# A change to a kernel

A Trainium2 kernel in Tile for eight cores. Each change is traced through the code before it is run; then its result is given, and at the end why.

## The inputs

From the reference program:

~~~python
kernel_name = 'mk_sandwich_d1_jaxref_r4_d23767'
_drawn_inputs = setup_float32
def setup_float32(seed: int=0):
    np.random.seed(seed)
    _w = jnp.asarray
    def _L0_attn_setup():
        import jax, jax.numpy as jnp
        import numpy as np
        def log_g(x):
            return jnp.where(x >= 0, jnp.log(jax.nn.relu(x) + 0.5), -jax.nn.softplus(-x))
        key = jax.random.key(0)
        k1, k2, k3 = jax.random.split(key, 3)
        B, S, D = (4, 1024, 512)
        D_INNER = int(D * 1.5)
        x = jax.random.normal(k1, (B, S, D), dtype=jnp.float32)
        w_hg = jax.random.normal(k2, (D, 2 * D_INNER), dtype=jnp.float32) * D ** (-0.5)
        w_out = jax.random.normal(k3, (D_INNER, D), dtype=jnp.float32) * D_INNER ** (-0.5)
        return {'x': x, 'w_hg': w_hg, 'w_out': w_out}
    _L0_attn_in = _L0_attn_setup()
    def _L0_ffn_setup():
        import jax, jax.numpy as jnp
        import numpy as np
        NUM_EXPERTS = 8
        TOP_K = 2
        EMB = 512
        MLP = 1024
        B, S = (4, 256)
        key = jax.random.key(0)
        ks = jax.random.split(key, 5)
        scale_x = 1.0
        return {'x': jax.random.normal(ks[0], (B, S, EMB), dtype=jnp.float32), 'gate_kernel': jax.random.normal(ks[1], (EMB, NUM_EXPERTS), dtype=jnp.float32) / np.sqrt(EMB), 'w0_kernel': jax.random.normal(ks[2], (NUM_EXPERTS, EMB, MLP), dtype=jnp.float32) / np.sqrt(EMB), 'w1_kernel': jax.random.normal(ks[3], (NUM_EXPERTS, EMB, MLP), dtype=jnp.float32) / np.sqrt(EMB), 'wo_kernel': jax.random.normal(ks[4], (NUM_EXPERTS, MLP, EMB), dtype=jnp.float32) / np.sqrt(MLP)}
    _L0_ffn_in = _L0_ffn_setup()
    _d = {'L0_attn_x': _L0_attn_in['x'], 'L0_attn_w_hg': _L0_attn_in['w_hg'], 'L0_attn_w_out': _L0_attn_in['w_out'], 'L0_ffn_gate_kernel': _L0_ffn_in['gate_kernel'], 'L0_ffn_w0_kernel': _L0_ffn_in['w0_kernel'], 'L0_ffn_w1_kernel': _L0_ffn_in['w1_kernel'], 'L0_ffn_wo_kernel': _L0_ffn_in['wo_kernel']}
    _x0 = _d['L0_attn_x']
    _d['L0_attn_x'] = jax.random.normal(jax.random.fold_in(jax.random.key(0), 1), (2, 1024, 512), dtype=_x0.dtype)
    del _x0
    return _d
def setup_float32(seed=0):
    import zlib
    import numpy as np
    out = dict(_drawn_inputs(seed))
    spreads = {}
    factors = {}
    for name, (base, spread) in spreads.items():
        noise = np.random.default_rng([zlib.crc32(name.encode()), seed]).standard_normal(out[name].shape)
        drawn = base * np.exp(spread * noise) if base else spread * noise
        out[name] = jnp.asarray(drawn.astype(out[name].dtype))
    for name, factor in factors.items():
        out[name] = (out[name] * factor).astype(out[name].dtype)
    return out
def setup_inputs():
    return {k: jnp.asarray(v).astype(jnp.bfloat16) for k, v in setup_float32(0).items()}
~~~

## The kernel

This version passes the check below.

~~~python
import numpy as np
from concourse import dve_ops, mybir
import concourse.bass as bass
from concourse.libnrt import PhysicalAddress, get_dma_mask_from_physical, logical_to_physical_core_id
BF = mybir.dt.bfloat16
F16 = mybir.dt.float16
F32 = mybir.dt.float32
I32 = mybir.dt.int32
U32 = mybir.dt.uint32
ALU = mybir.AluOpType
ACT = mybir.ActivationFunctionType
ET = mybir.EngineType
RG = [list(range(8))]
EPS = 1e-5
DEPTH = 4
NE = 4
W = 512
BIG = 3.38e38
LOADS = (9, 20)
YW = 768
def input_shard_spec():
    return {
        "L0_attn_x": ("core_a", ("core_b", "hbm"), None),
        "L0_ffn_w0_kernel": ("hbm", None, None),
        "L0_ffn_w1_kernel": ("hbm", None, None),
        "L0_ffn_wo_kernel": ("hbm", None, None),
    }
def kernel(tc, ins, outs):
    nc = tc.nc
    pe = nc.tensor
    x_in = ins["L0_attn_x"]
    whg_in = ins["L0_attn_w_hg"]
    wout_in = ins["L0_attn_w_out"]
    g_in = ins["L0_ffn_gate_kernel"]
    w0_in, w1_in, wo_in = ins["L0_ffn_w0_kernel"], ins["L0_ffn_w1_kernel"], ins["L0_ffn_wo_kernel"]
    out = outs[0]
    ctab = np.zeros((8, 20), np.float32)
    for c in range(8):
        for s in range(8):
            m = 1.0 if (s // 4 == c // 4 and s % 4 < c % 4) else 0.0
            ctab[c, s] = m
            ctab[c, 8 + s] = 1.0 - m
        ctab[c, 16:20] = NE * (c % 2) + np.arange(NE)
    ctab_t = nc.inline_tensor(ctab, name="ctab")
    sb_cm = tc.sbuf_pool(name="sb", bufs=1)
    sb = sb_cm.__enter__()
    at_cm = tc.sbuf_pool(name="at", bufs=1)
    ps_cm = tc.psum_pool(name="ps", bufs=1)
    ps = ps_cm.__enter__()
    at = at_cm.__enter__()
    chain = []
    def load(dst, src):
        d = nc.sync.dma_start(out=dst, in_=src)
        if len(chain) >= DEPTH:
            tc.add_manual_dep(d.ins, chain[-DEPTH].ins.name, mybir.DependencyInfo(mybir.DependencyClass.Sync, mybir.DependencyReason.DATA), reason="pace")
        chain.append(d)
    x_sb = sb.tile([128, 2, 512], BF, name="x_sb")
    nc.sync.dma_start(out=x_sb[:, 0], in_=x_in[0, 0:128])
    nc.scalar.dma_start(out=x_sb[:, 1], in_=x_in[0, 128:256])
    whg = at.tile([128, 4, 1536], BF, name="whg")
    whg_v = whg_in.rearrange("(k p) e -> p k e", p=128)
    for lo in (0, 384):
        nc.sync.dma_start(out=whg[:, :, lo:lo + 384], in_=whg_v[:, :, lo:lo + 384])
        nc.sync.dma_start(out=whg[:, :, 768 + lo:1152 + lo], in_=whg_v[:, :, 768 + lo:1152 + lo])
    wout = at.tile([128, 6, 512], BF, name="wout")
    nc.sync.dma_start(out=wout[:], in_=wout_in.rearrange("(k p) d -> p k d", p=128))
    gk = sb.tile([128, 4, 8], BF, name="gk")
    nc.sync.dma_start(out=gk[:], in_=g_in.rearrange("(k p) e -> p k e", p=128))
    pid = nc.sync.partition_id()
    cm = sb.tile([128, 20], F32, name="cm")
    nc.sync.dma_start(out=cm[:], in_=ctab_t[bass.ds(pid, 1), :].to_broadcast([128, 20]))
    wts, walls, pieces = [], [], []
    for e in range(NE):
        wall = sb.tile([128, 24, 512], BF, name=f"wall_{e}")
        walls.append(wall)
        w0 = wall[:, 0:8].rearrange("p (k a) m -> p k (a m)", a=2)
        w1 = wall[:, 8:16].rearrange("p (k a) m -> p k (a m)", a=2)
        wo = wall[:, 16:24]
        for dst, srcw in ((w0, w0_in[e]), (w1, w1_in[e]), (wo, wo_in[e])):
            n = dst.shape[1]
            sv = srcw.rearrange("(k p) m -> p k m", p=128)
            for q in range(4):
                pieces.append((dst[:, q * n // 4:(q + 1) * n // 4], sv[:, q * n // 4:(q + 1) * n // 4]))
        wts.append((w0, w1, wo))
    def load_weights(lo, hi, after=None):
        for i in range(lo, hi):
            load(*pieces[i])
            if after is not None:
                tc.add_manual_dep(chain[-1].ins, after.ins.name, mybir.DependencyInfo(mybir.DependencyClass.Sync, mybir.DependencyReason.DATA), reason="pace")
    load_weights(0, LOADS[0])
    hb = [ps.tile([128, 512], F32, name=f"hb{i}") for i in range(4)]
    yb = [ps.tile([128, 512], F32, name=f"yb{i}") for i in range(2)]
    G = ps.tile([128, 512], F32, name="G")
    CP = ps.tile([128, 512], F32, name="CP")
    H0 = CP[:].bitcast(F16)[:, 0:512].rearrange("p (a b) -> p a b", a=4)
    H = [H0, yb[1][:].bitcast(F16)[:, 0:512].rearrange("p (a b) -> p a b", a=4)]
    zb = sb.tile([128, 512], BF, name="zb")
    nc.vector.memset(zb[:], 0.0)
    def warm(n, rhs):
        for _ in range(n):
            pe.matmul(hb[3][:, 0:rhs.shape[1]], zb[:, 0:128], rhs, start=True, stop=True, skip_group_check=True)
    for z in (G, CP):
        pe.matmul(z[:], zb[:, 0:128], zb[:], start=True, stop=True, skip_group_check=True)
    warm(7, zb[:])
    tiny = sb.tile([128, 1], F32, name="tiny")
    nc.vector.memset(tiny[:], 0.0)
    epst = sb.tile([128, 1], F32, name="epst")
    nc.vector.memset(epst[:], EPS)
    nc.scalar.activation(tiny[:], tiny[:], ACT.Sqrt)
    ebase = sb.tile([128, 4], F32, name="ebase")
    nc.vector.memset(ebase[:], float(np.e))
    cx = sb.tile([128, 2, 5], F32, name="cx")
    c0 = sb.tile([128, 2, 5], F32, name="c0")
    nc.vector.memset(c0[:], 1.0)
    nc.vector.memset(c0[:, :, 0:1], 0.0)
    nc.vector.memset(cx[:], 0.0)
    mone = sb.tile([128, 4], F32, name="mone")
    nc.vector.memset(mone[:], -1.0)
    zeros = sb.tile([128, 256], F32, name="zeros")
    nc.vector.memset(zeros[:], 0.0)
    onesf = sb.tile([128, 9], F32, name="onesf")
    nc.vector.memset(onesf[:], 1.0)
    ones16 = sb.tile([128, 128], F16, name="ones16")
    nc.gpsimd.memset(ones16[:], 1.0)
    id16 = sb.tile([128, 128], F16, name="id16")
    nc.gpsimd.affine_select(out=id16[:], in_=ones16[:], pattern=[[-1, 128]], compare_op=ALU.is_equal, fill=0.0, base=0, channel_multiplier=1)
    ones = sb.tile([128, 128], BF, name="ones")
    nc.gpsimd.memset(ones[:], 1.0)
    tri = sb.tile([128, 128], BF, name="tri")
    nc.gpsimd.affine_select(out=tri[:], in_=ones[:], pattern=[[1, 128]], compare_op=ALU.is_gt, fill=0.0, base=0, channel_multiplier=-1)
    idb = sb.tile([128, 128], BF, name="idb")
    nc.gpsimd.affine_select(out=idb[:], in_=ones[:], pattern=[[-1, 128]], compare_op=ALU.is_equal, fill=0.0, base=0, channel_multiplier=1)
    def std(mv, nm):
        sd = sb.tile([128, 1], F32, name=f"sd_{nm}")
        nc.scalar.activation(sd[:], mv[:, 1:2], ACT.Sqrt, bias=epst[:])
        return sd
    def recip(sd, nm):
        rs = sb.tile([128, 1], F32, name=f"rs_{nm}")
        nc.vector.reciprocal(rs[:], sd[:])
        return rs
    def table(func, after):
        return nc.scalar.activation(tiny[:], after, func, scale=0.0, bias=epst[:])
    x1s = sb.tile([128, 2, 512], F32, name="x1s")
    x2n = sb.tile([128, 2, 512], F16, name="x2n")
    xpe = sb.tile([128, 2, 512], F16, name="xpe")
    ypo = sb.tile([128, 2, 512], BF, name="ypo")
    ype = sb.tile([128, 2, 512], BF, name="ype")
    xo = sb.tile([128, 2, 512], BF, name="xo")
    every = walls[0][:, 0:16].rearrange("p (r t) d -> p r t d", t=2)
    recv = sb.tile([48, 256], F16, name="recv")
    lgm = sb.tile([128, 2, 8], F32, name="lgm")
    lgo = sb.tile([128, 2, 8], F32, name="lgo")
    shift = sb.tile([128, 2], F32, name="shift")
    posm = sb.tile([128, 4, NE], F32, name="posm")
    w12 = sb.tile([128, 4, 2], F32, name="w12")
    slot = sb.tile([128, 4, 2], F32, name="slot")
    cnt_i = sb.tile([1, 16], I32, name="cnt_i")
    off_i = sb.tile([1, 16], I32, name="off_i")
    yp = [[sb.tile([128, 2, YW], BF, name=f"yp{h}{i}") for i in range(2)] for h in range(2)]
    mkz = sb.tile([128, 8, NE], BF, name="mkz")
    nc.vector.memset(mkz[:], 0.0)
    sA = sb.tile([128, 6, 9], F32, name="sA")
    sH = sb.tile([128, 6, 9], F32, name="sH")
    nc.vector.memset(sA[:], 0.0)
    nc.vector.memset(sH[:], 0.0)
    def to_pair(cc, dst, srcap, sem):
        for arm in tc.SwitchCoreId([ET.Pool], n=128):
            pa = PhysicalAddress.from_phys(arm.pa.phys ^ 1)
            cc.remote_dma(dst, srcap, remote_sem=sem, pid=pa.pnc, routing_id=pa.rid, dma_engine_mask=0xFFFF)
        cc.wait_inc(sem, 16, acquire=[dst])
    cc_cm = tc.collective(replica_groups=RG, shared_outs=[recv[:], xpe[:], lgo[:]], sems=3)
    cc = cc_cm.__enter__()
    xnT = at.tile([128, 4, 256], F16, name="xnT")
    mvs, sds = [], []
    for t in range(2):
        st = sb.tile([128, 6], F32, name=f"st_x{t}")
        mv = sb.tile([128, 2], F32, name=f"mv_x{t}")
        nc.vector.bn_stats(st[:], x_sb[:, t])
        nc.vector.bn_aggr(mv[:], st[:])
        mvs.append(mv)
        sds.append(std(mv, f"x{t}"))
    table(ACT.Sigmoid, sds[1][:])
    for t in range(2):
        mv, rs = mvs[t], recip(sds[t], f"x{t}")
        xn = sb.tile([128, 512], F16, name=f"xn{t}")
        nc.vector.tensor_scalar(out=xn[:], in0=x_sb[:, t], scalar1=mv[:, 0:1], scalar2=rs[:], op0=ALU.subtract, op1=ALU.mult)
        for k in range(4):
            pe.transpose(H[t][:, k], xn[:, k * 128:(k + 1) * 128], id16[:])
        (nc.scalar.copy if t == 0 else nc.vector.tensor_copy)(xnT[:, :, t * 128:(t + 1) * 128], H[t])
    hl = at.tile([128, 6, 256], F16, name="hl")
    Ac = at.tile([128, 6, 256], F16, name="Ac")
    with tc.sbuf_pool(name="sc", bufs=3) as sc:
        A_, S_, V_ = {}, {}, {}
        def scanA(j):
            nc.vector.tensor_tensor_scan(out=Ac[:, j], data0=A_[j][:], data1=zeros[:], initial=1.0, op0=ALU.mult, op1=ALU.add)
        def scanH(j):
            nc.vector.tensor_tensor_scan(out=hl[:, j], data0=A_[j][:], data1=V_[j][:], initial=0.0, op0=ALU.mult, op1=ALU.add)
        def gv(j):
            hg, sg, g = S_[j]
            if j in VEC:
                nc.vector.scalar_tensor_tensor(out=g[:], in0=hg[:, 0], scalar=0.5, in1=sg[:, 0], op0=ALU.add, op1=ALU.max)
            v = sc.tile([128, 256], F32, name="v")
            nc.gpsimd.tensor_tensor(out=v[:], in0=g[:], in1=sg[:, 1], op=ALU.mult)
            V_[j] = v
        VEC = (0, 4, 5)
        order = {0: ["A0", "g0"], 1: ["A1", "h0"], 2: ["A2", "h1"], 3: ["A3", "h2"], 4: ["g4", "A4"], 5: ["g5", "h3", "A5", "h4", "h5"]}
        with tc.manual_schedule(engines={ET.DVE}):
            for j in range(6):
                hg = hb[j % 4][:].rearrange("p (s c) -> p s c", s=2)
                for s in range(2):
                    for k in range(4):
                        pe.matmul(hg[:, s], whg[:, k, s * 768 + j * 128:s * 768 + (j + 1) * 128], xnT[:, k], start=(k == 0), stop=(k == 3), skip_group_check=True)
                a = sc.tile([128, 256], F32, name="a", bufs=6)
                nc.scalar.activation(a[:], hg[:, 1], ACT.Sigmoid, scale=-1.0)
                A_[j] = a
                sg = sc.tile([128, 2, 256], F32, name="sg")
                g = sc.tile([128, 256], F32, name="g")
                S_[j] = (hg, sg, g)
                if j not in VEC:
                    rl = sc.tile([128, 256], F32, name="rl")
                    ng = sc.tile([128, 256], F32, name="ng")
                    nc.scalar.activation(ng[:], hg[:, 0], ACT.Relu, scale=-1.0)
                    nc.scalar.activation(rl[:], hg[:, 0], ACT.Relu)
                    nc.scalar.activation(sg[:, 1], hg[:, 1], ACT.Sigmoid)
                    nc.scalar.activation(sg[:, 0], ng[:], ACT.Sigmoid, scale=-1.0)
                    nc.gpsimd.tensor_tensor(out=g[:], in0=rl[:], in1=sg[:, 0], op=ALU.add)
                    gv(j)
                else:
                    last_a = nc.scalar.activation(sg[:], hg, ACT.Sigmoid)
                for op in order[j]:
                    {"A": scanA, "h": scanH, "g": gv}[op[0]](int(op[1]))
    pe.transpose(H0[0:6, 0], Ac[:, :, 255], id16[:])
    pe.transpose(H0[0:6, 1], hl[:, :, 255], id16[:])
    endsT = sb.tile([6, 256], F16, name="endsT")
    ecp = nc.vector.tensor_copy(endsT[:], H0[0:6, 0:2].rearrange("p a b -> p (a b)"))
    warm(12, hl[:, 5])
    inc = cc.remote_dma_broadcast_einops(recv[:], endsT[:], remote_sem=cc.sems[0], repeat="R p f -> S (R p) f")
    cc.wait_inc(cc.sems[0], inc, acquire=[recv[:]])
    def later(ins_):
        tc.add_manual_dep(ins_.ins, ecp.ins.name, mybir.DependencyInfo(mybir.DependencyClass.Sync, mybir.DependencyReason.DATA), reason="idle time")
    iota1 = sb.tile([128, 512], F16, name="iota1")
    later(nc.gpsimd.iota(iota1[:], pattern=[[1, 512]], base=1, channel_multiplier=0, allow_small_or_imprecise_dtypes=True))
    sp = table(ACT.Sqrt, sds[1][:])
    tc.add_manual_dep(sp.ins, last_a.ins.name, mybir.DependencyInfo(mybir.DependencyClass.Sync, mybir.DependencyReason.DATA), reason="table")
    for q in range(4):
        yz = nc.scalar.copy(yp[q // 2][q % 2][:].rearrange("p d s -> p (d s)").rearrange("p (a b) -> p a b", b=512), zb[:].unsqueeze(1).to_broadcast([128, 3, 512]))
        tc.add_manual_dep(yz.ins, last_a.ins.name, mybir.DependencyInfo(mybir.DependencyClass.Sync, mybir.DependencyReason.DATA), reason="idle time")
    for t in range(2):
        for j in range(6):
            pe.matmul(yb[t][:], hl[:, j, t * 128:(t + 1) * 128], wout[:, j], start=(j == 0), stop=False, skip_group_check=True)
    for i in range(2):
        pe.transpose(H0[:, i, 0:48], recv[:, i * 128:(i + 1) * 128], id16[0:48, 0:48])
    for _ in range(4):
        pe.matmul(hb[3][:], recv[:, 0:128], zb[0:48, :], start=True, stop=True, skip_group_check=True)
    rv = [H0[:, i, 0:48].rearrange("p (r i) -> p i r", r=8) for i in range(2)]
    cm_m = cm[:, 0:8].unsqueeze(1).to_broadcast([128, 6, 8])
    cm_n = cm[:, 8:16].unsqueeze(1).to_broadcast([128, 6, 8])
    nc.vector.tensor_tensor(out=sA[:, :, 1:9], in0=rv[0], in1=cm_n, op=ALU.max)
    nc.vector.tensor_tensor(out=sH[:, :, 1:9], in0=rv[1], in1=cm_m, op=ALU.mult)
    hin = sb.tile([128, 6, 9], F32, name="hin")
    hs = nc.vector.tensor_tensor_scan(out=hin[:].rearrange("p a b -> p (a b)"), data0=sA[:].rearrange("p a b -> p (a b)"), data1=sH[:].rearrange("p a b -> p (a b)"), initial=0.0, op0=ALU.mult, op1=ALU.add)
    load_weights(LOADS[0], LOADS[1], hs)
    Ah = at.tile([128, 6, 256], F16, name="Ah")
    for j in range(6):
        if True:
            nc.vector.tensor_scalar(out=Ah[:, j], in0=Ac[:, j], scalar1=hin[:, j, 8:9], scalar2=None, op0=ALU.mult)
    for t in range(2):
        for j in range(6):
            pe.matmul(yb[t][:], Ah[:, j, t * 128:(t + 1) * 128], wout[:, j], start=False, stop=(j == 5), skip_group_check=True)
    warm(14, Ah[:, 5])
    x2T = at.tile([128, 2, 4, 128], F16, name="x2T")
    TB = [z[:].bitcast(F16)[:, 0:256].rearrange("p (a b) -> p a b", a=2) for z in (CP, G, hb[0], hb[1])]
    def tpose(t, h):
        for k in range(2):
            pe.transpose(TB[2 * t + h][:, k], x2n[:, t, (2 * h + k) * 128:(2 * h + k + 1) * 128], id16[:])
        (nc.scalar.copy if h == 0 else nc.vector.tensor_copy)(x2T[:, t, 2 * h:2 * h + 2], TB[2 * t + h])
    def logits(t):
        lp = (hb[2], yb[0])[t][:, 0:8]
        for k in range(4):
            pe.matmul(lp, x2T[:, t, k], gk[:, k], start=(k == 0), stop=(k == 3), skip_group_check=True)
        nc.scalar.copy(lgm[:, t], lp)
    def bn(t, srcap, nm):
        st = sb.tile([128, 6], F32, name=f"st_{nm}{t}")
        nc.vector.bn_stats(st[:], srcap)
        return st
    def ag(t, st, nm):
        mv = sb.tile([128, 2], F32, name=f"mv_{nm}{t}")
        nc.vector.bn_aggr(mv[:], st[:])
        return mv, std(mv, f"{nm}{t}")
    def resid(t, rs):
        nc.vector.scalar_tensor_tensor(out=x1s[:, t], in0=yb[t][:], scalar=rs[:], in1=x_sb[:, t], op0=ALU.mult, op1=ALU.add)
    def norm(t, mv2, rs2):
        nc.vector.tensor_scalar(out=x2n[:, t], in0=x1s[:, t], scalar1=mv2[:, 0:1], scalar2=rs2[:], op0=ALU.subtract, op1=ALU.mult)
    with tc.manual_schedule(engines={ET.DVE}):
        mo0, so0 = ag(0, bn(0, yb[0][:], "o"), "o")
        ro0 = recip(so0, "o0")
        resid(0, ro0)
        mo1, so1 = ag(1, bn(1, yb[1][:], "o"), "o")
        by0 = bn(0, x1s[:, 0], "y")
        ro1 = recip(so1, "o1")
        my0, sy0 = ag(0, by0, "y")
        resid(1, ro1)
        ry0 = recip(sy0, "y0")
        by1 = bn(1, x1s[:, 1], "y")
        norm(0, my0, ry0)
        my1, sy1 = ag(1, by1, "y")
        ry1 = recip(sy1, "y1")
        norm(1, my1, ry1)
        h0, h1 = (mo0, ro0), (mo1, ro1)
    table(ACT.Silu, ry1[:])
    to_pair(cc, xpe[:], x2n[:], cc.sems[1])
    for t, hh in ((0, h0), (1, h1)):
        nc.gpsimd.tensor_tensor(out=shift[:, t:t + 1], in0=hh[0][:, 0:1], in1=hh[1][:], op=ALU.mult)
    with tc.manual_schedule(engines={ET.PE}):
        for t in range(2):
            for h in range(2):
                tpose(t, h)
        for t in range(2):
            logits(t)
    to_pair(cc, lgo[:], lgm[:], cc.sems[2])
    mx = sb.tile([128, 4, 8], F32, name="mx")
    ix = sb.tile([128, 4, 8], U32, name="ix")
    for t in range(4):
        lg = (lgm if t < 2 else lgo)[:, t % 2]
        mxi = nc.vector.max(mx[:, t], lg)
        nc.vector.max_index(ix[:, t], mx[:, t], lg)
    load_weights(LOADS[1], 12 * NE, mxi)
    dd = sb.tile([128, 4], F32, name="dd")
    nc.gpsimd.tensor_tensor(out=dd[:], in0=mx[:, :, 1], in1=mx[:, :, 0], op=ALU.subtract)
    nc.gpsimd.tensor_tensor(out=dd[:], in0=ebase[:], in1=dd[:], op=ALU.pow)
    den = sb.tile([128, 4], F32, name="den")
    nc.gpsimd.tensor_scalar(out=den[:], in0=dd[:], scalar1=1.0, scalar2=None, op0=ALU.add)
    nc.gpsimd.tensor_tensor(out=w12[:, :, 0], in0=den[:], in1=mone[:], op=ALU.pow)
    nc.gpsimd.tensor_tensor(out=w12[:, :, 1], in0=dd[:], in1=w12[:, :, 0], op=ALU.mult)
    mjj = sb.tile([128, 4, 2, NE], BF, name="mjj")
    nc.vector.tensor_tensor(out=mjj[:], in0=cm[:, 16:20].unsqueeze(1).unsqueeze(1).to_broadcast([128, 4, 2, NE]), in1=ix[:, :, 0:2].unsqueeze(3).to_broadcast([128, 4, 2, NE]), op=ALU.is_equal)
    mk = mkz[:, 4:8]
    nc.vector.tensor_tensor(out=mk, in0=mjj[:, :, 0], in1=mjj[:, :, 1], op=ALU.add)
    rp = G[:, 32:56].rearrange("p (t e) -> p t e", t=6)
    for s_ in range(1, 5):
        pe.matmul(rp[:, 0:5], ones[:], mkz[:, 4 - s_:9 - s_], start=(s_ == 1), stop=False, skip_group_check=True)
    pe.matmul(rp[:, 0:4], tri[:], mk, start=False, stop=True, skip_group_check=True)
    for i in range(2):
        pe.matmul(rp[:, 5], ones[:], mk[:, i], start=(i == 0), stop=(i == 1), skip_group_check=True)
    for _ in range(1):
        pe.matmul(hb[3][0:32, :], mkz[:].rearrange("p a b -> p (a b)"), zb[:], start=True, stop=True, skip_group_check=True)
    nc.vector.scalar_tensor_tensor(out=posm[:], in0=rp[:, 0:4], scalar=1.0, in1=mk, op0=ALU.add, op1=ALU.mult)
    nc.vector.tensor_scalar(out=cnt_i[:, 0:4], in0=rp[0:1, 4], scalar1=1.0, scalar2=None, op0=ALU.max)
    rsb = sb.tile([128, 6, NE], F32, name="rsb")
    nc.vector.tensor_copy(rsb[:], rp)
    xt = [x2n[:, 0], x2n[:, 1], xpe[:, 0], xpe[:, 1]]
    cc_cm.__exit__(None, None, None)
    at_cm.__exit__(None, None, None)
    ff_cm = tc.sbuf_pool(name="ff", bufs=2)
    ff = ff_cm.__enter__()
    srs = {}
    def shapes(eng, first, cols, n, top, nm):
        regs = [eng.alloc_register(f"{nm}{i}") for i in range(n)]
        eng.load(regs, cnt_i[0:1, cols:cols + n])
        rs_ = [eng.shape_register(first + i) for i in range(n)]
        cs = [eng.snap(r, donate=True, min_val=1, max_val=top) for r in regs]
        for i in range(0, n, 4):
            eng.move_shape(rs_[i:i + 4], [[(1, c), (1, 1), (1, 1), (1, 1)] for c in cs[i:i + 4]])
        for i, sr in enumerate(rs_):
            srs[eng, first + i] = sr
    def dyn(eng, i, ap):
        return ap.shape_from_register(srs[eng, i])
    shapes(pe, 0, 0, 1, W, "cntp")
    shapes(nc.scalar, 0, 0, 4, W, "cnta")
    aux = [yb[0], yb[1], G, CP]
    axn = [0]
    lb = hb
    lbn = [0]
    def onehot(e, t, P):
        o, i = P[t][:], iota1[:]
        if e > 0:
            o, i = dyn(nc.vector, e, o), dyn(nc.vector, e, i)
        nc.vector.tensor_scalar(out=o, in0=i, scalar1=posm[:, t, e:e + 1], scalar2=None, op0=ALU.is_equal)
    def onehots():
        return [ff.tile([128, W], BF, name=f"P{t}") for t in range(4)]
    def bank():
        axn[0] += 1
        return aux[axn[0] % 4]
    def gather(e, P, d, xg):
        z = bank()
        for t in range(4):
            pe.matmul(dyn(pe, e, z[:]), xt[t][:, d * 128:(d + 1) * 128], dyn(pe, e, P[t][:]), start=(t == 0), stop=(t == 3), skip_group_check=True)
        def evac():
            if d % 2 == 0:
                nc.scalar.activation(dyn(nc.scalar, e, xg[:, d]), dyn(nc.scalar, e, z[:]), ACT.Copy)
            else:
                nc.vector.tensor_copy(dyn(nc.vector, e, xg[:, d]), dyn(nc.vector, e, z[:]))
        return evac
    muls = []
    pend = []
    def flush():
        for f in pend:
            f()
        pend.clear()
    def L1(e, xg, fill):
        w0, w1, _ = wts[e]
        hT = ff.tile([128, 8, W], BF, name="hT")
        for m in range(8):
            h = [lb[lbn[0] % 4], lb[(lbn[0] + 1) % 4]]
            lbn[0] += 2
            for s, wt in ((0, w0), (1, w1)):
                for k in range(4):
                    pe.matmul(dyn(pe, e, h[s][:]), wt[:, k, m * 128:(m + 1) * 128], dyn(pe, e, xg[:, k]), start=(k == 0), stop=(k == 3), skip_group_check=True)
            sl_ = ff.tile([128, W], BF, name="sl", bufs=3)
            nc.scalar.activation(dyn(nc.scalar, e, sl_[:]), dyn(nc.scalar, e, h[0][:]), ACT.Silu)
            mul = nc.vector.custom_op(dve_ops.TENSOR_MUL_SAT, out=dyn(nc.vector, e, hT[:, m]), in0=dyn(nc.vector, e, sl_[:]), in1=dyn(nc.vector, e, h[1][:]), s0=BIG, s1=-BIG)
            muls.append(mul)
            flush()
            for f in fill.get(m, ()):
                r_ = f()
                if r_ is not None:
                    pend.append(r_)
        return hT
    def L2(e, hT, d):
        wo = wts[e][2]
        z = bank()
        for k in range(8):
            pe.matmul(dyn(pe, e, z[:]), wo[:, k, d * 128:(d + 1) * 128], dyn(pe, e, hT[:, k]), start=(k == 0), stop=(k == 7), skip_group_check=True)
        def evac(regions=(1, 0)):
            cp, off = (nc.scalar.copy, offa) if d % 2 == 0 else (nc.vector.tensor_copy, offv)
            if 1 in regions:
                cp(yp[1][d % 2][:, d // 2, bass.ds(off[4 + e], 256)], z[:, bass.ds(off[8 + e], 256)])
            if 0 in regions:
                cp(yp[0][d % 2][:, d // 2, bass.ds(off[e], 256)], z[:, 0:256])
        return evac
    P0 = onehots()
    for t in range(4):
        onehot(0, t, P0)
    shapes(nc.vector, 0, 0, 4, W, "cntv")
    xgs = [ff.tile([128, 4, W], BF, name="xg", bufs=4) for _ in range(4)]
    g0 = [bank() for _ in range(4)]
    for t in range(4):
        for d in range(4):
            pe.matmul(dyn(pe, 0, g0[d][:]), xt[t][:, d * 128:(d + 1) * 128], dyn(pe, 0, P0[t][:]), start=(t == 0), stop=(t == 3), skip_group_check=True)
    for d in range(4):
        nc.scalar.activation(dyn(nc.scalar, 0, xgs[0][:, d]), dyn(nc.scalar, 0, g0[d][:]), ACT.Copy)
    incl = sb.tile([128, 2, 5], F32, name="incl")
    def prep_offsets():
        nc.vector.tensor_copy(cx[:, 0, 1:5], rsb[:, 5])
        nc.vector.tensor_tensor(out=cx[:, 1, 1:5], in0=rsb[:, 4], in1=rsb[:, 5], op=ALU.subtract)
        nc.vector.tensor_tensor_scan(out=incl[:].rearrange("p a b -> p (a b)"), data0=c0[:].rearrange("p a b -> p (a b)"), data1=cx[:].rearrange("p a b -> p (a b)"), initial=0.0, op0=ALU.mult, op1=ALU.add)
        nc.vector.tensor_copy(off_i[:, 0:8].rearrange("p (a b) -> p a b", a=2), incl[0:1, :, 0:4])
        nc.vector.tensor_copy(off_i[:, 8:12], rsb[0:1, 5])
        fl = sb.tile([1, 2], F32, name="fl")
        nc.vector.tensor_tensor(out=fl[:, 0:1], in0=incl[0:1, 0, 4:5], in1=incl[0:1, 1, 4:5], op=ALU.max)
        nc.vector.tensor_scalar(out=fl[:, 1:2], in0=fl[:, 0:1], scalar1=384.0, scalar2=511.0, op0=ALU.is_gt, op1=ALU.mult)
        nc.vector.tensor_scalar(out=cnt_i[:, 4:5], in0=fl[:, 1:2], scalar1=1.0, scalar2=None, op0=ALU.add)
        nc.vector.tensor_scalar(out=cnt_i[:, 5:6], in0=fl[:, 1:2], scalar1=127.0 / 511.0, scalar2=1.0, op0=ALU.mult, op1=ALU.add)
    def prep_slots():
        gs = sb.tile([128, 4, NE], F32, name="gs")
        nc.vector.scalar_tensor_tensor(out=gs[:, 0:2], in0=rsb[:, 0:2], scalar=1.0, in1=incl[:, 0, 0:4].unsqueeze(1).to_broadcast([128, 2, NE]), op0=ALU.add, op1=ALU.add)
        bB = sb.tile([128, NE], F32, name="bB")
        nc.vector.tensor_tensor(out=bB[:], in0=incl[:, 1, 0:4], in1=rsb[:, 5], op=ALU.subtract)
        nc.vector.scalar_tensor_tensor(out=gs[:, 2:4], in0=rsb[:, 2:4], scalar=1.0, in1=bB[:].unsqueeze(1).to_broadcast([128, 2, NE]), op0=ALU.add, op1=ALU.add)
        gm = sb.tile([128, 4, 2, NE], F32, name="gm")
        nc.vector.tensor_tensor(out=gm[:], in0=gs[:].unsqueeze(2).to_broadcast([128, 4, 2, NE]), in1=mjj[:], op=ALU.mult)
        nc.vector.reduce_sum(slot[:].unsqueeze(3), gm[:], axis=mybir.AxisListType.X)
    def offsets(eng, cols, n, top, nm):
        rg = [eng.alloc_register(f"{nm}{e}") for e in range(n)]
        eng.load(rg, off_i[0:1, cols:cols + n])
        return [eng.snap(r, donate=True, min_val=0, max_val=top[i // 4]) for i, r in enumerate(rg)]
    offa, offv = [], []
    def prep_regs():
        offa.extend(offsets(nc.scalar, 0, 12, (512, 512, 256), "offa"))
        offv.extend(offsets(nc.vector, 0, 12, (512, 512, 256), "offv"))
        shapes(pe, 1, 1, 5, W, "cntq")
        shapes(nc.vector, 4, 4, 1, W, "widv")
    C = ff.tile([128, 4, 4, 128], F16, name="C", bufs=1)
    pas = {}
    def cmat(t):
        pa = ff.tile([128, 512], F16, name="pa", bufs=4)
        pb = ff.tile([128, 512], F16, name="pb", bufs=4)
        for j, q in enumerate((pa, pb)):
            nc.vector.tensor_scalar(out=q[:], in0=iota1[:], scalar1=slot[:, t, j:j + 1], scalar2=w12[:, t, j:j + 1], op0=ALU.is_equal, op1=ALU.mult)
        nc.gpsimd.tensor_tensor(out=pa[:], in0=pa[:], in1=pb[:], op=ALU.add)
        pas[t] = pa
    def ctrans(t):
        z = bank()
        for q in range(4):
            pe.matmul(z[:, q * 128:(q + 1) * 128], pas[t][:, q * 128:(q + 1) * 128], idb[:], start=True, stop=True, skip_group_check=True)
        return lambda: (nc.scalar.copy if t % 2 == 0 else nc.vector.tensor_copy)(C[:, t].rearrange("p a b -> p (a b)"), z[:])
    hts = []
    Ps = [P0, onehots(), None, None]
    prep_offsets()
    ysl = walls[1][:, 0:8].rearrange("p (h s) d -> p h s d", h=2)
    acc = [z[:] for z in hb]
    def ytrans(h, sl, z):
        for d in range(4):
            o, i = z[:, d * 128:(d + 1) * 128], idb[:]
            if sl == 3:
                o, i = dyn(pe, 5, o), dyn(pe, 5, i)
            pe.matmul(o, yp[h][d % 2][:, d // 2, sl * 128:(sl + 1) * 128], i, start=True, stop=True, skip_group_check=True)
        if sl == 3:
            nc.vector.tensor_copy(dyn(nc.vector, 4, ysl[:, h, sl]), dyn(nc.vector, 4, z[:]))
        else:
            (nc.scalar.copy if sl % 2 == 0 else nc.vector.tensor_copy)(ysl[:, h, sl], z[:])
    def combine(t):
        for sl in range(4):
            o, r = acc[t], ysl[:, t // 2, sl]
            if sl == 3:
                o, r = dyn(pe, 4, o), dyn(pe, 4, r)
            pe.matmul(o, C[:, t, sl], r, start=(sl == 0), stop=False, skip_group_check=True)
    def idadd(t):
        pe.matmul(acc[t], idb[:], ype[:, t], start=False, stop=True, skip_group_check=True)
    with tc.manual_schedule(engines={ET.PE, ET.DVE, ET.Activation}):
        for e in range(4):
            fill = {m: [] for m in range(8)}
            if e < 3:
                for d in range(4):
                    fill[d + (3 if e == 0 else 0)].append(lambda e=e, d=d: gather(e + 1, Ps[e + 1], d, xgs[e + 1]))
            if e > 0:
                for d in range(4):
                    fill[d + (0 if e == 3 else 4)].append(lambda e=e, d=d: L2(e - 1, hts[e - 1], d))
            if e == 0:
                for t in range(4):
                    fill[1].append(lambda t=t: onehot(1, t, Ps[1]))
                fill[2].append(prep_regs)
                fill[7].append(prep_slots)
            if e < 2:
                Ps[e + 2] = onehots()
                for t in range(4):
                    fill[4 + t].append(lambda e=e, t=t: onehot(e + 2, t, Ps[e + 2]))
            if e == 2:
                c2_cm = tc.collective(replica_groups=RG, shared_outs=[ype[:], walls[0][:]], sems=10)
                c2 = c2_cm.__enter__()
                for t in range(4):
                    fill[2 * t].append(lambda t=t: cmat((t + 2) % 4))
            if e == 3:
                for t in range(4):
                    fill[4 + t].append(lambda t=t: ctrans((t + 2) % 4))
            hts.append(L1(e, xgs[e], fill))
        table(ACT.Sqrt, hts[3][:, 7, 0:1])
        flush()
        ev = [L2(3, hts[3], d) for d in range(4)]
        for f in ev:
            f((1,))
        for sl in range(4):
            ytrans(1, sl, (hb[0], hb[1], hb[3], hb[0])[sl])
        for f in ev:
            f((0,))
        combine(2)
        nc.scalar.copy(ypo[:, 0], acc[2])
        combine(3)
        nc.vector.tensor_copy(ypo[:, 1], acc[3])
        for sl in range(4):
            ytrans(0, sl, bank())
        combine(0)
    to_pair(c2, ype[:, 0], ypo[:, 0], c2.sems[0])
    to_pair(c2, ype[:, 1], ypo[:, 1], c2.sems[1])
    with tc.manual_schedule(engines={ET.PE}):
        idadd(0)
        combine(1)
        idadd(1)
    ov = out.rearrange("b (q t p) d -> p (b q) t d", t=2, p=128)
    with tc.manual_schedule(engines={ET.DVE}):
        fs_, nbs, x2s = [], [], []
        def fnb(t):
            nb = sb.tile([128, 1], F32, name=f"nb{t}")
            nc.vector.scalar_tensor_tensor(out=nb[:], in0=fs_[t][0][:, 0:1], scalar=fs_[t][1][:], in1=shift[:, t:t + 1], op0=ALU.mult, op1=ALU.add)
            nbs.append(nb)
        def fx2(t):
            x2 = ff.tile([128, 512], F32, name="x2")
            nc.vector.scalar_tensor_tensor(out=x2[:], in0=acc[t], scalar=fs_[t][1][:], in1=x1s[:, t], op0=ALU.mult, op1=ALU.add)
            x2s.append(x2)
        def fxo(t):
            nc.vector.tensor_scalar(out=xo[:, t], in0=x2s[t][:], scalar1=nbs[t][:], scalar2=None, op0=ALU.subtract)
        for t in range(2):
            mf, sf = ag(t, bn(t, acc[t], "f"), "f")
            fs_.append((mf, recip(sf, f"f{t}")))
            fnb(t)
            fx2(t)
            fxo(t)
    for t in range(2):
        for arm in tc.SwitchCoreId([ET.Pool, ET.SP, ET.Activation], n=512):
            lgc = arm.logical
            r = lgc % 8
            par = arm.pa.node_id & 1
            phys = [logical_to_physical_core_id(lgc - r + q, par, trn_type="TRN2") for q in range(8)]
            bits = [bin(get_dma_mask_from_physical(phys[q], phys[0])).count("1") for q in range(1, 8)]
            if r:
                pa_ = PhysicalAddress.from_phys(phys[0], node_id=arm.pa.node_id)
                c2.remote_dma(every[:, r, t], xo[:, t], remote_sem=c2.sems[2 + 4 * t + r // 2], pid=pa_.pnc, routing_id=pa_.rid, dma_engine_mask=get_dma_mask_from_physical(arm.pa.phys, phys[0]))
            else:
                nc.sync.dma_start(out=ov[:, 0, t], in_=xo[:, t])
                for q in range(4):
                    lo = max(2 * q, 1)
                    c2.wait_inc(c2.sems[2 + 4 * t + q], sum(bits[lo - 1:2 * q + 1]), acquire=[every[:, lo:2 * q + 2, t]])
                    (nc.sync if q < 2 else nc.scalar).dma_start(out=ov[:, lo:2 * q + 2, t], in_=every[:, lo:2 * q + 2, t])
    c2_cm.__exit__(None, None, None)
    ff_cm.__exit__(None, None, None)
    ps_cm.__exit__(None, None, None)
    sb_cm.__exit__(None, None, None)
~~~

## The check

Each version is built for the chip and then run in the instruction-level simulator with its race detector on. The run must end, and the outputs must be finite and agree with the reference within bounds. A version can fail by a data race, a semaphore race, a deadlock, NaN or inf, wrong values, a read of memory that it has not written, or a refusal by the build. The simulator fills memory that was never written with NaN and refuses most reads of bytes that still belong to an earlier tile. Tile gives a tile its slot at its first write; tiles of one tag take their slots in the order in which the code first writes them, while other ready work may be reordered; a deadlock over slots is found when the kernel is built.

## Change 1, to the kernel above

~~~diff
--- before.py
+++ after.py
@@ -154,11 +154,12 @@
     posm = sb.tile([128, 4, NE], F32, name="posm")
     w12 = sb.tile([128, 4, 2], F32, name="w12")
     slot = sb.tile([128, 4, 2], F32, name="slot")
-    cnt_i = sb.tile([1, 16], I32, name="cnt_i")
+    cnt_i = sb.tile([1, 32], I32, name="cnt_i")
+    nc.vector.memset(cnt_i[:], 1)
     off_i = sb.tile([1, 16], I32, name="off_i")
     yp = [[sb.tile([128, 2, YW], BF, name=f"yp{h}{i}") for i in range(2)] for h in range(2)]
-    mkz = sb.tile([128, 8, NE], BF, name="mkz")
-    nc.vector.memset(mkz[:], 0.0)
+    mk = sb.tile([128, 4, NE], BF, name="mk")
+    posf = sb.tile([128, 2], F32, name="posf")
     sA = sb.tile([128, 6, 9], F32, name="sA")
     sH = sb.tile([128, 6, 9], F32, name="sH")
     nc.vector.memset(sA[:], 0.0)
@@ -307,7 +308,6 @@
         ry1 = recip(sy1, "y1")
         norm(1, my1, ry1)
         h0, h1 = (mo0, ro0), (mo1, ro1)
-    table(ACT.Silu, ry1[:])
     to_pair(cc, xpe[:], x2n[:], cc.sems[1])
     for t, hh in ((0, h0), (1, h1)):
         nc.gpsimd.tensor_tensor(out=shift[:, t:t + 1], in0=hh[0][:, 0:1], in1=hh[1][:], op=ALU.mult)
@@ -318,6 +318,7 @@
         for t in range(2):
             logits(t)
     to_pair(cc, lgo[:], lgm[:], cc.sems[2])
+    table(ACT.Silu, lgm[:, 1, 0:1])
     mx = sb.tile([128, 4, 8], F32, name="mx")
     ix = sb.tile([128, 4, 8], U32, name="ix")
     for t in range(4):
@@ -334,20 +335,25 @@
     nc.gpsimd.tensor_tensor(out=w12[:, :, 1], in0=dd[:], in1=w12[:, :, 0], op=ALU.mult)
     mjj = sb.tile([128, 4, 2, NE], BF, name="mjj")
     nc.vector.tensor_tensor(out=mjj[:], in0=cm[:, 16:20].unsqueeze(1).unsqueeze(1).to_broadcast([128, 4, 2, NE]), in1=ix[:, :, 0:2].unsqueeze(3).to_broadcast([128, 4, 2, NE]), op=ALU.is_equal)
-    mk = mkz[:, 4:8]
-    nc.vector.tensor_tensor(out=mk, in0=mjj[:, :, 0], in1=mjj[:, :, 1], op=ALU.add)
-    rp = G[:, 32:56].rearrange("p (t e) -> p t e", t=6)
-    for s_ in range(1, 5):
-        pe.matmul(rp[:, 0:5], ones[:], mkz[:, 4 - s_:9 - s_], start=(s_ == 1), stop=False, skip_group_check=True)
-    pe.matmul(rp[:, 0:4], tri[:], mk, start=False, stop=True, skip_group_check=True)
+    nc.vector.tensor_tensor(out=mk[:], in0=mjj[:, :, 0], in1=mjj[:, :, 1], op=ALU.add)
+    rp = G[:, 32:60].rearrange("p (t e) -> p t e", t=7)
+    rf = G[:, 60:62]
+    def count(o, w, i, start=False, stop=False):
+        pe.matmul(o, w[:], i, start=start, stop=stop, skip_group_check=True)
+    count(rp[:, 0:4], tri, mk[:], start=True)
+    count(rp[:, 1:4:2], ones, mk[:, 0:3:2], stop=True)
+    count(rf, tri, mk[:, 2:4, 0], start=True)
+    count(rf[:, 1:2], ones, mk[:, 2, 0:1])
     for i in range(2):
-        pe.matmul(rp[:, 5], ones[:], mk[:, i], start=(i == 0), stop=(i == 1), skip_group_check=True)
-    for _ in range(1):
-        pe.matmul(hb[3][0:32, :], mkz[:].rearrange("p a b -> p (a b)"), zb[:], start=True, stop=True, skip_group_check=True)
-    nc.vector.scalar_tensor_tensor(out=posm[:], in0=rp[:, 0:4], scalar=1.0, in1=mk, op0=ALU.add, op1=ALU.mult)
-    nc.vector.tensor_scalar(out=cnt_i[:, 0:4], in0=rp[0:1, 4], scalar1=1.0, scalar2=None, op0=ALU.max)
-    rsb = sb.tile([128, 6, NE], F32, name="rsb")
-    nc.vector.tensor_copy(rsb[:], rp)
+        count(rf, ones, mk[:, i, 0:1].to_broadcast([128, 2]), stop=(i == 1))
+    for i in range(4):
+        count(rp[:, 6], ones, mk[:, i], start=(i == 0), stop=(i == 3))
+    for i in range(2):
+        count(rp[:, 4:6], ones, mk[:, i:i + 3:2], start=(i == 0), stop=(i == 1))
+    nc.vector.scalar_tensor_tensor(out=posm[:], in0=rp[:, 0:4], scalar=1.0, in1=mk[:], op0=ALU.add, op1=ALU.mult)
+    nc.vector.scalar_tensor_tensor(out=posf[:], in0=rf, scalar=1.0, in1=mk[:, 2:4, 0], op0=ALU.add, op1=ALU.mult)
+    nc.vector.tensor_scalar(out=cnt_i[:, 0:16].rearrange("p (e k) -> p k e", k=4)[:, 0:3], in0=rp[0:1, 4:7], scalar1=1.0, scalar2=None, op0=ALU.max)
+    rsb = sb.tile([128, 7, NE], F32, name="rsb")
     xt = [x2n[:, 0], x2n[:, 1], xpe[:, 0], xpe[:, 1]]
     cc_cm.__exit__(None, None, None)
     at_cm.__exit__(None, None, None)
@@ -365,39 +371,46 @@
             srs[eng, first + i] = sr
     def dyn(eng, i, ap):
         return ap.shape_from_register(srs[eng, i])
-    shapes(pe, 0, 0, 1, W, "cntp")
-    shapes(nc.scalar, 0, 0, 4, W, "cnta")
+    shapes(pe, 2, 2, 1, W, "cntp")
+    shapes(nc.scalar, 2, 2, 1, W, "cnta")
     aux = [yb[0], yb[1], G, CP]
     axn = [0]
     lb = hb
     lbn = [0]
     def onehot(e, t, P):
-        o, i = P[t][:], iota1[:]
+        o, i = P[t][:], iota1[:, 0:P[t].shape[1]]
         if e > 0:
-            o, i = dyn(nc.vector, e, o), dyn(nc.vector, e, i)
-        nc.vector.tensor_scalar(out=o, in0=i, scalar1=posm[:, t, e:e + 1], scalar2=None, op0=ALU.is_equal)
+            o, i = dyn(nc.vector, 4 * e + t // 2, o), dyn(nc.vector, 4 * e + t // 2, i)
+        p = posf[:, t - 2:t - 1] if e == 0 and t > 1 else posm[:, t, e:e + 1]
+        nc.vector.tensor_scalar(out=o, in0=i, scalar1=p, scalar2=None, op0=ALU.is_equal)
     def onehots():
-        return [ff.tile([128, W], BF, name=f"P{t}") for t in range(4)]
+        return [ff.tile([128, 256], BF, name=f"P{t}") for t in range(4)]
     def bank():
         axn[0] += 1
         return aux[axn[0] % 4]
-    def gather(e, P, d, xg):
+    def gather(e, P, d):
         z = bank()
         for t in range(4):
-            pe.matmul(dyn(pe, e, z[:]), xt[t][:, d * 128:(d + 1) * 128], dyn(pe, e, P[t][:]), start=(t == 0), stop=(t == 3), skip_group_check=True)
+            h = t // 2
+            pe.matmul(dyn(pe, 4 * e + h, z[:, h * 256:(h + 1) * 256]), xt[t][:, d * 128:(d + 1) * 128], dyn(pe, 4 * e + h, P[t][:]), start=(t % 2 == 0), stop=(t % 2 == 1), skip_group_check=True)
         def evac():
+            xg = xgs[e][d % 2]
             if d % 2 == 0:
-                nc.scalar.activation(dyn(nc.scalar, e, xg[:, d]), dyn(nc.scalar, e, z[:]), ACT.Copy)
+                nc.scalar.activation(dyn(nc.scalar, 4 * e, xg[:, d // 2, 0:256]), dyn(nc.scalar, 4 * e, z[:, 0:256]), ACT.Copy)
+                nc.scalar.copy(xg[:, d // 2, bass.ds(offa[8 + e], 256)], z[:, 256:512])
             else:
-                nc.vector.tensor_copy(dyn(nc.vector, e, xg[:, d]), dyn(nc.vector, e, z[:]))
+                nc.vector.tensor_copy(dyn(nc.vector, 4 * e, xg[:, d // 2, 0:256]), dyn(nc.vector, 4 * e, z[:, 0:256]))
+                nc.vector.tensor_copy(xg[:, d // 2, bass.ds(offv[8 + e], 256)], z[:, 256:512])
         return evac
+    def T(e):
+        return 4 * e + 2
     muls = []
     pend = []
     def flush():
         for f in pend:
             f()
         pend.clear()
-    def L1(e, xg, fill):
+    def L1(e, fill):
         w0, w1, _ = wts[e]
         hT = ff.tile([128, 8, W], BF, name="hT")
         for m in range(8):
@@ -405,10 +418,10 @@
             lbn[0] += 2
             for s, wt in ((0, w0), (1, w1)):
                 for k in range(4):
-                    pe.matmul(dyn(pe, e, h[s][:]), wt[:, k, m * 128:(m + 1) * 128], dyn(pe, e, xg[:, k]), start=(k == 0), stop=(k == 3), skip_group_check=True)
+                    pe.matmul(dyn(pe, T(e), h[s][:]), wt[:, k, m * 128:(m + 1) * 128], dyn(pe, T(e), xgs[e][k % 2][:, k // 2]), start=(k == 0), stop=(k == 3), skip_group_check=True)
             sl_ = ff.tile([128, W], BF, name="sl", bufs=3)
-            nc.scalar.activation(dyn(nc.scalar, e, sl_[:]), dyn(nc.scalar, e, h[0][:]), ACT.Silu)
-            mul = nc.vector.custom_op(dve_ops.TENSOR_MUL_SAT, out=dyn(nc.vector, e, hT[:, m]), in0=dyn(nc.vector, e, sl_[:]), in1=dyn(nc.vector, e, h[1][:]), s0=BIG, s1=-BIG)
+            nc.scalar.activation(dyn(nc.scalar, T(e), sl_[:]), dyn(nc.scalar, T(e), h[0][:]), ACT.Silu)
+            mul = nc.vector.custom_op(dve_ops.TENSOR_MUL_SAT, out=dyn(nc.vector, T(e), hT[:, m]), in0=dyn(nc.vector, T(e), sl_[:]), in1=dyn(nc.vector, T(e), h[1][:]), s0=BIG, s1=-BIG)
             muls.append(mul)
             flush()
             for f in fill.get(m, ()):
@@ -420,7 +433,7 @@
         wo = wts[e][2]
         z = bank()
         for k in range(8):
-            pe.matmul(dyn(pe, e, z[:]), wo[:, k, d * 128:(d + 1) * 128], dyn(pe, e, hT[:, k]), start=(k == 0), stop=(k == 7), skip_group_check=True)
+            pe.matmul(dyn(pe, T(e), z[:]), wo[:, k, d * 128:(d + 1) * 128], dyn(pe, T(e), hT[:, k]), start=(k == 0), stop=(k == 7), skip_group_check=True)
         def evac(regions=(1, 0)):
             cp, off = (nc.scalar.copy, offa) if d % 2 == 0 else (nc.vector.tensor_copy, offv)
             if 1 in regions:
@@ -428,35 +441,33 @@
             if 0 in regions:
                 cp(yp[0][d % 2][:, d // 2, bass.ds(off[e], 256)], z[:, 0:256])
         return evac
-    P0 = onehots()
+    P0 = [ff.tile([128, W], BF, name=f"Pf{t}", bufs=1) for t in range(4)]
     for t in range(4):
         onehot(0, t, P0)
-    shapes(nc.vector, 0, 0, 4, W, "cntv")
-    xgs = [ff.tile([128, 4, W], BF, name="xg", bufs=4) for _ in range(4)]
+    nc.vector.tensor_copy(rsb[:], rp)
+    shapes(nc.vector, 0, 0, 16, W, "cntv")
+    xgs = [[ff.tile([128, 2, W], BF, name=f"xg{i}", bufs=4) for i in range(2)] for _ in range(4)]
     g0 = [bank() for _ in range(4)]
     for t in range(4):
         for d in range(4):
-            pe.matmul(dyn(pe, 0, g0[d][:]), xt[t][:, d * 128:(d + 1) * 128], dyn(pe, 0, P0[t][:]), start=(t == 0), stop=(t == 3), skip_group_check=True)
+            pe.matmul(dyn(pe, T(0), g0[d][:]), xt[t][:, d * 128:(d + 1) * 128], dyn(pe, T(0), P0[t][:]), start=(t == 0), stop=(t == 3), skip_group_check=True)
     for d in range(4):
-        nc.scalar.activation(dyn(nc.scalar, 0, xgs[0][:, d]), dyn(nc.scalar, 0, g0[d][:]), ACT.Copy)
+        nc.scalar.activation(dyn(nc.scalar, T(0), xgs[0][d % 2][:, d // 2]), dyn(nc.scalar, T(0), g0[d][:]), ACT.Copy)
     incl = sb.tile([128, 2, 5], F32, name="incl")
     def prep_offsets():
-        nc.vector.tensor_copy(cx[:, 0, 1:5], rsb[:, 5])
-        nc.vector.tensor_tensor(out=cx[:, 1, 1:5], in0=rsb[:, 4], in1=rsb[:, 5], op=ALU.subtract)
+        nc.vector.tensor_copy(cx[:, :, 1:5], rsb[:, 4:6])
         nc.vector.tensor_tensor_scan(out=incl[:].rearrange("p a b -> p (a b)"), data0=c0[:].rearrange("p a b -> p (a b)"), data1=cx[:].rearrange("p a b -> p (a b)"), initial=0.0, op0=ALU.mult, op1=ALU.add)
         nc.vector.tensor_copy(off_i[:, 0:8].rearrange("p (a b) -> p a b", a=2), incl[0:1, :, 0:4])
-        nc.vector.tensor_copy(off_i[:, 8:12], rsb[0:1, 5])
+        nc.vector.tensor_copy(off_i[:, 8:12], rsb[0:1, 4])
         fl = sb.tile([1, 2], F32, name="fl")
         nc.vector.tensor_tensor(out=fl[:, 0:1], in0=incl[0:1, 0, 4:5], in1=incl[0:1, 1, 4:5], op=ALU.max)
         nc.vector.tensor_scalar(out=fl[:, 1:2], in0=fl[:, 0:1], scalar1=384.0, scalar2=511.0, op0=ALU.is_gt, op1=ALU.mult)
-        nc.vector.tensor_scalar(out=cnt_i[:, 4:5], in0=fl[:, 1:2], scalar1=1.0, scalar2=None, op0=ALU.add)
-        nc.vector.tensor_scalar(out=cnt_i[:, 5:6], in0=fl[:, 1:2], scalar1=127.0 / 511.0, scalar2=1.0, op0=ALU.mult, op1=ALU.add)
+        nc.vector.tensor_scalar(out=cnt_i[:, 16:17], in0=fl[:, 1:2], scalar1=1.0, scalar2=None, op0=ALU.add)
+        nc.vector.tensor_scalar(out=cnt_i[:, 17:18], in0=fl[:, 1:2], scalar1=127.0 / 511.0, scalar2=1.0, op0=ALU.mult, op1=ALU.add)
     def prep_slots():
         gs = sb.tile([128, 4, NE], F32, name="gs")
-        nc.vector.scalar_tensor_tensor(out=gs[:, 0:2], in0=rsb[:, 0:2], scalar=1.0, in1=incl[:, 0, 0:4].unsqueeze(1).to_broadcast([128, 2, NE]), op0=ALU.add, op1=ALU.add)
-        bB = sb.tile([128, NE], F32, name="bB")
-        nc.vector.tensor_tensor(out=bB[:], in0=incl[:, 1, 0:4], in1=rsb[:, 5], op=ALU.subtract)
-        nc.vector.scalar_tensor_tensor(out=gs[:, 2:4], in0=rsb[:, 2:4], scalar=1.0, in1=bB[:].unsqueeze(1).to_broadcast([128, 2, NE]), op0=ALU.add, op1=ALU.add)
+        for r_ in range(2):
+            nc.vector.scalar_tensor_tensor(out=gs[:, 2 * r_:2 * r_ + 2], in0=rsb[:, 2 * r_:2 * r_ + 2], scalar=1.0, in1=incl[:, r_, 0:4].unsqueeze(1).to_broadcast([128, 2, NE]), op0=ALU.add, op1=ALU.add)
         gm = sb.tile([128, 4, 2, NE], F32, name="gm")
         nc.vector.tensor_tensor(out=gm[:], in0=gs[:].unsqueeze(2).to_broadcast([128, 4, 2, NE]), in1=mjj[:], op=ALU.mult)
         nc.vector.reduce_sum(slot[:].unsqueeze(3), gm[:], axis=mybir.AxisListType.X)
@@ -468,8 +479,9 @@
     def prep_regs():
         offa.extend(offsets(nc.scalar, 0, 12, (512, 512, 256), "offa"))
         offv.extend(offsets(nc.vector, 0, 12, (512, 512, 256), "offv"))
-        shapes(pe, 1, 1, 5, W, "cntq")
-        shapes(nc.vector, 4, 4, 1, W, "widv")
+        shapes(pe, 4, 4, 14, W, "cntq")
+        shapes(nc.scalar, 4, 4, 12, W, "cntb")
+        shapes(nc.vector, 16, 16, 1, W, "widv")
     C = ff.tile([128, 4, 4, 128], F16, name="C", bufs=1)
     pas = {}
     def cmat(t):
@@ -493,17 +505,17 @@
         for d in range(4):
             o, i = z[:, d * 128:(d + 1) * 128], idb[:]
             if sl == 3:
-                o, i = dyn(pe, 5, o), dyn(pe, 5, i)
+                o, i = dyn(pe, 17, o), dyn(pe, 17, i)
             pe.matmul(o, yp[h][d % 2][:, d // 2, sl * 128:(sl + 1) * 128], i, start=True, stop=True, skip_group_check=True)
         if sl == 3:
-            nc.vector.tensor_copy(dyn(nc.vector, 4, ysl[:, h, sl]), dyn(nc.vector, 4, z[:]))
+            nc.vector.tensor_copy(dyn(nc.vector, 16, ysl[:, h, sl]), dyn(nc.vector, 16, z[:]))
         else:
             (nc.scalar.copy if sl % 2 == 0 else nc.vector.tensor_copy)(ysl[:, h, sl], z[:])
     def combine(t):
         for sl in range(4):
             o, r = acc[t], ysl[:, t // 2, sl]
             if sl == 3:
-                o, r = dyn(pe, 4, o), dyn(pe, 4, r)
+                o, r = dyn(pe, 16, o), dyn(pe, 16, r)
             pe.matmul(o, C[:, t, sl], r, start=(sl == 0), stop=False, skip_group_check=True)
     def idadd(t):
         pe.matmul(acc[t], idb[:], ype[:, t], start=False, stop=True, skip_group_check=True)
@@ -512,7 +524,7 @@
             fill = {m: [] for m in range(8)}
             if e < 3:
                 for d in range(4):
-                    fill[d + (3 if e == 0 else 0)].append(lambda e=e, d=d: gather(e + 1, Ps[e + 1], d, xgs[e + 1]))
+                    fill[d + (3 if e == 0 else 0)].append(lambda e=e, d=d: gather(e + 1, Ps[e + 1], d))
             if e > 0:
                 for d in range(4):
                     fill[d + (0 if e == 3 else 4)].append(lambda e=e, d=d: L2(e - 1, hts[e - 1], d))
@@ -533,7 +545,7 @@
             if e == 3:
                 for t in range(4):
                     fill[4 + t].append(lambda t=t: ctrans((t + 2) % 4))
-            hts.append(L1(e, xgs[e], fill))
+            hts.append(L1(e, fill))
         table(ACT.Sqrt, hts[3][:, 7, 0:1])
         flush()
         ev = [L2(3, hts[3], d) for d in range(4)]
~~~

### Trace

1. The diff, in order.
 - `cnt_i` grows to [1,32] and is memset to 1. `mkz` becomes `mk` [128,4,4], and `posf` [128,2] is new.
 - The Silu `table` call moves after `logits` and reads `lgm`.
 - The counting matmuls are rewritten: `rp` is G columns 32:60 in seven rows, `rf` is G 60:62. One `hb[3]` warm matmul goes.
 - `cnt_i` is filled as (e,k). `rsb` has seven rows, and its copy moves below the first one-hots.
 - Shape registers are renumbered to 4e+k, 16 and 17.
 - P tiles shrink to 256 columns, with a new tag `Pf{t}`. `xg` splits into tags `xg0` and `xg1`.
 - `gather` uses two bank halves and packs the second at a register offset. `prep_offsets` and `prep_slots` are simplified.

2. Counts in G. Do the several `start=True` matmuls destroy one another?
 - `count(rp[:, 0:4], tri, mk[:], start=True)` writes columns 32:48 and sets their bits. `rp[:, 1:4:2]` then adds `mk[:, 0:3:2]`, so row 1 gains tile 0's total and row 3 gains tile 2's.
 - `count(rf, tri, mk[:, 2:4, 0], start=True)` clears the bank's bits but not its data, as the Trainium skill's PSUM page says. Rows 0:4 are finished by then. `rf[:, 1:2]` adds tile 2, and the i loop adds tiles 0 and 1 to both columns.
 - Row 6 starts at i=0 and adds for i=1..3. Rows 4:6 take `mk[:, 0:3:2]` and then `mk[:, 1:4:2]`, so row 4 is t0+t1 and row 5 is t2+t3. No group is reopened after another's start.
 - All these matmuls wait on the same `mk`, become ready together, and stand in code order. The skill's tensor-engine page keeps MATMULs in program order once issued.

3. Meaning of the rows. Row 4 is the own count, row 5 the pair core's, row 6 the total. Rows 0:4 are ranks within a half. `rf` is the rank of tiles 2 and 3 over all four tiles for expert 0, which `onehot` selects by `posf[:, t - 2:t - 1] if e == 0 and t > 1`. Each half has 256 tokens and `posm` is rank+1, so a value never exceeds 256, the width of P.

4. `cnt_i` layout. `rearrange("p (e k) -> p k e", k=4)[:, 0:3]` has shape [1,3,4], as does `rp[0:1, 4:7]`. Element 4e+k is own, other, total for k=0,1,2. k=3 would be unwritten, yet `shapes(nc.vector, 0, 0, 16, ...)` loads it: is that NaN or a zero below `min_val=1`? `nc.vector.memset(cnt_i[:], 1)` supplies a 1 first.

5. Register coverage.
 - PE has 2, then 4..17 from `shapes(pe, 4, 4, 14, ...)`. ACT has 2, then 4..15. DVE has 0..15, then 16.
 - PE uses T(0)=2, T(1..3)=6,10,14, halves 4,5,8,9,12,13, and 16,17. ACT uses 2,6,10,14 and 4,8,12. DVE uses 4e, 4e+1, T(e) and 16. All exist.
 - `prep_regs` runs in fill[2] of e=0 and the first `gather(1,...)` in fill[3]. `onehot(1,...)` in fill[1] needs DVE 4 and 5, loaded before the loop.
 - `cnt_i[16:18]` comes from `prep_offsets`, called before the loop. Values are 1 or 512, and 1 or 128.
 - The limit on shape registers or allocated registers is not among the printed lines; nothing shown is exceeded.
 - A 256-wide operand under top `W` resembles `idb`, 128 wide, which already took a register declared with that top.

6. Gather, e=1, d=0, with own=120 and other=130 for instance. t=0,1 write z[:,0:120]. t=2 starts at z[:,256:386], clearing bits over the bank, but the first half is complete, and t=3 adds only to the second. The ACT copy writes xg columns 0:120, then `bass.ds(offa[8 + e], 256)` writes 120:376. L1 reads T(1)=250 columns: 0:120 and 120:250, all filled.
 - own=0: the first copy writes column 0, then offset 0 overwrites it.
 - Total 0: one column is read, and it has been written.
 - Largest: own=256 ends at 512, the row's end. `off_i[8:12]` is `rsb[0:1, 4]`, the own count, and its snap top is 256.

7. Does the full 256-column copy read unwritten PSUM? G and CP were filled by the 512-wide zero matmuls, and yb[0], yb[1] by the 512-wide `wout` groups. The fp16 overlays stop at fp32 column 255, so z[:,256:512] holds finite fp32. Columns past the total are outside every L1 read.

8. Ordering of the two copies. For one d both run on one engine, and d even and odd use separate tiles `xg0`, `xg1`, with k%2 and k//2 matching on the read. The second write overlaps the first in the same tile; Tile tracks that write after write and the matmul reads after it.

9. The moved `rsb` copy. Its source is G, and `g0[1]` is G (axn 2). Could the gather overwrite the counts first? The copy stands before the `g0` matmuls in the code, so a write after read makes PE wait on DVE. The copy needs nothing from PE beyond the counts, so no cycle forms. `rsb` is first read in `prep_offsets`, later.

10. Offsets and slots. `cx[:, :, 1:5]` takes rows 4 and 5, own and other; formerly other was total minus own. `c0` resets each row, so `incl[:, r_, 0:4]` is the exclusive prefix of each half. The old other-half slot subtracted own from an overall rank; the new rank is already within the half, so the sum agrees. `off_i[8:12]` still means the own count for L2's split of z at `off[8 + e]`.

11. Slots of `ff`. P0 is tag `Pf`, one slot each. Ps[1] is written at e=0 fill[1], Ps[2] from fill[4], Ps[3] at e=1 fill[4..7], taking Ps[1]'s slot, whose last readers are the gathers in e=0 fill[3..6]. No slot cycle. P and Pf take 4096+4096 bytes against the former 8192; `xg` keeps 16384. Growth elsewhere is tens of bytes.

12. Silu table. It reads `lgm[:, 1, 0:1]`, written by the second `logits` copy, with scale 0.0. The values are finite and the remote DMA only reads `lgm`. The removed warm matmul has no reader.

13. Operands. `posf` reads one PSUM input and one SBUF input; `mk` strides and the step-0 broadcast are moving-operand steps in the free dimension, starting at partition 0. No GpSimd instruction gains a PSUM operand.

14. Weighing. No certain fault was met. The riskiest new access is the offset write of 256 columns into `xg`; it is closed by the 256 top on `offa[8 + e]`, by the full earlier writes of all four banks, and by T(e) bounding L1's reads. What remains is the unseen register limit. The forecast is a pass.

Verdict before the run: it passes the check (chance of passing: 79 in 100).

### Result

The version passed the check.

## Why change 1 passed

A near version read memory that it had not written, or went out of bounds:

~~~text
concourse.bass_interp.WorkerFailure: Worker process crashed during simulation: 1 (exit code 1), 2 (exit code 1), 5 (exit code 1), 6 (exit code 1), 7 (exit code 1), 8 (exit code 1)
Worker 1 raised RuntimeError: Attempt to read data for sbuf tensor cnt_i_192 (id: 42) accessed memory that's partially uninitialized
(The other workers' errors are in this exception's `raised`, and on stderr.)
~~~

From that version to this one:

~~~diff
--- before.py
+++ after.py
@@ -156,4 +156,5 @@
     slot = sb.tile([128, 4, 2], F32, name="slot")
     cnt_i = sb.tile([1, 32], I32, name="cnt_i")
+    nc.vector.memset(cnt_i[:], 1)
     off_i = sb.tile([1, 16], I32, name="off_i")
     yp = [[sb.tile([128, 2, YW], BF, name=f"yp{h}{i}") for i in range(2)] for h in range(2)]
~~~

The new register layout is four entries per expert, but the fill writes only three of them: `cnt_i[:, 0:16].rearrange("p (e k) -> p k e", k=4)[:, 0:3]`. Elements 3, 7, 11 and 15 get nothing from it. `shapes(nc.vector, 0, 0, 16, W, "cntv")` nevertheless loads `cnt_i[0:1, 0:16]` in one go. The added `nc.vector.memset(cnt_i[:], 1)` gives those elements a value, and 1 also meets the `min_val=1` of the snap. `shapes(pe, 4, 4, 14, ...)` and `shapes(nc.scalar, 4, 4, 12, ...)` cross the gaps at 7, 11 and 15.

The near version differs by that one line. Its message, a read of `cnt_i_192` that is "partially uninitialized", fits exactly this: part of the range written, part not. The message does not name the load; the likely first one is the 16-entry Vector load, since the earlier PE and ACT loads read only element 2, which the fill writes. The rule, that a load may not touch unwritten bytes, comes from the check and the message. The old kernel's loads covered only columns that its own writes had filled.

The other risk, stale columns in the 256-wide copies, is closed by the 512-wide writes to all four banks and by `T(e)` bounding the reads of `xg`.

On a chip. No chip run of this version is shown, and a pass in the simulator leaves that open.

The trace in hindsight. The forecast was right. Step 4 decided it: it asked whether "k=3 would be unwritten", named the 16-entry Vector load and closed the question with the memset, which is the near version's fault. Step 14 ranked the `xg` offset write as the riskiest access instead; the near run shows `cnt_i` was at least as exposed.

The byte counts of step 11 bear a recount. It says "`xg` keeps 16384". Each former tile was 4 × 512 × 2 = 4096 bytes and there were four; the new pair is 2048 + 2048 bytes, four of each, so 16384 holds. Its P total holds too: 4 × 2 × 512 = 4096 and 4 × 1024 = 4096. No step of the trace is found false.

Step 5 left the register limit open; the pass settles it for the build and simulator.

To carry over. When a count table is re-laid with a padded stride and one load spans the whole table, check that every element in the loaded range, padding included, is written first with a value that the register's declared bounds allow.
